# A change to a kernel

A Trainium2 kernel in raw Bass. Each change is traced through the code before it is run; then its result is given, and at the end why.

## The inputs

The reference program's inputs, by name, type and shape:

~~~text
x: float32 [64, 256, 256]
ctx_1024: float32 [64, 77, 256]
mask_BxSxS2_ik0: int32 [64, 256, 77]
g_xattn: float32 [1]
g_ffn: float32 [1]
L0_xattn_W: float32 [256, 256]
L0_xattn_b: float32 [256]
L0_ffn_weight: float32 [256, 256]
~~~

## The kernel

This version passes the check below.

~~~python
from contextlib import ExitStack
import concourse.bass as bass
from concourse import mybir
F32 = mybir.dt.float32
F32R = mybir.dt.float32r
I32 = mybir.dt.int32
ALU = mybir.AluOpType
ACT = mybir.ActivationFunctionType
AX = mybir.AxisListType
P = 128
B = 32
N = 8
R = 4
AHEAD = 5
EPS = 1e-5
ROOT = 16.0
NEG = -1e9
DMA = 16
def flamingo_block(nc: bass.Bass, x: bass.AP, ctx: bass.AP, mask: bass.AP, g_xattn: bass.AP,
                   g_ffn: bass.AP, w_q: bass.AP, b_q: bass.AP, w_ffn: bass.AP, out: bass.AP):
    NB, S, D = x.shape
    K = ctx.shape[1]
    T = S // P
    C = D // P
    assert ROOT * ROOT == D and T == 2 and C == 2 and K <= P and NB % N == 0 and 2 * C * K <= 512 and T * D <= 512
    x_rows = x.rearrange("b (p j) d -> b p j d", j=T)
    out_rows = out.rearrange("b (p j) d -> b p j d", j=T)
    mask_pairs = mask.rearrange("b (p j) k -> p b j k", j=T)
    ctx_keys = ctx.rearrange("b k d -> k b d")
    G = P // B
    H = -(-2 * K // B)
    ctx_cols = ctx.rearrange("b k (i e) -> i (b k) e", i=G)
    wq_rows = w_q.rearrange("(p c) i -> p c i", c=C)
    with ExitStack() as stack:
        def sb(name, shape, dt=F32):
            return stack.enter_context(nc.sbuf_tensor(name, shape, dt))
        def ps(name, shape):
            return stack.enter_context(nc.psum_tensor(name, shape, F32))
        def sem(name):
            return stack.enter_context(nc.semaphore(name))
        ident = sb("ident", [P, P])
        ident_r = sb("ident_r", [P, P], F32R)
        wq_raw = sb("wq_raw", [P, C, D])
        wq_c = sb("wq_c", [P, C, D])
        wf_raw = sb("wf_raw", [P, C, D])
        wf_neg = sb("wf_neg", [P, C, D])
        wf_sign = sb("wf_sign", [P, C, D])
        wf_c = sb("wf_c", [P, C, D])
        wf_t = sb("wf_t", [P, C, D], F32R)
        row_sum = sb("row_sum", [P, 2 * C])
        row_mean = sb("row_mean", [P, 2 * C])
        bq_col = sb("bq_col", [P, C])
        g_raw = sb("g_raw", [P, 2])
        g_tanh = sb("g_tanh", [P, 2])
        gate_ffn = sb("gate_ffn", [P, T])
        minus_half = sb("minus_half", [P, 2, T])
        eps = sb("eps", [P, 2, T])
        one = sb("one", [P, 1])
        first_exp = sb("first_exp", [P, 1])
        wq_copy = sb("wq_copy", [P, D])
        x_in = sb("x_in", [P, N, T, D])
        mask_in = sb("mask_in", [P, N, T, K], I32)
        ctx_v = sb("ctx_v", [K, N, D])
        ctx_sq = sb("ctx_sq", [P, 2, H, B, C])
        ctx_t = sb("ctx_t", [P, 2, C, H * B])
        m_sb = sb("m_sb", [P, C, R, K])
        xs = sb("xs", [P, R, T, D])
        xs_r = sb("xs_r", [P, 2, T, D], F32R)
        x_t = sb("x_t", [P, 2, C, S])
        neg_mask = sb("neg_mask", [P, 2, T, K])
        neg_l = sb("neg_l", [P, 2, T, K])
        neg_max = sb("neg_max", [P, R, T])
        prob = sb("prob", [P, 2, T, K])
        prob_sum = sb("prob_sum", [P, R, T])
        recip = sb("recip", [P, R, T])
        p_t = sb("p_t", [K, 2, S])
        x1 = sb("x1", [P, R, T, D])
        x1_hi = sb("x1_hi", [P, 2, C, S], F32R)
        x1_lo = sb("x1_lo", [P, 2, C, S], F32R)
        st = sb("st", [P, R, 2, T, 3])
        ve = sb("ve", [P, R, 2, T])
        rstd = sb("rstd", [P, R, 2, T])
        bias1 = sb("bias1", [P, R, T])
        c2 = sb("c2", [P, R, T])
        ffn_scaled = sb("ffn_scaled", [P, 2, D])
        y = sb("y", [P, R, T, D])
        xt_ps = ps("xt_ps", [P, C, S])
        ctx_ps = ps("ctx_ps", [P, 512])
        l_ps = ps("l_ps", [P, 512])
        pt_ps = ps("pt_ps", [P, 512])
        pv_ps = ps("pv_ps", [P, T, D])
        x1t_ps = ps("x1t_ps", [P, C, S])
        ffn_ps = [ps(f"ffn_ps{j}", [P, 512]) for j in range(T)]
        wq_loaded = sem("wq_loaded")
        bq_loaded = sem("bq_loaded")
        gates_loaded = sem("gates_loaded")
        wf_loaded = sem("wf_loaded")
        ident_ready = sem("ident_ready")
        half_ready = sem("half_ready")
        ident_r_ready = sem("ident_r_ready")
        gate_ready = sem("gate_ready")
        tanh_ready = sem("tanh_ready")
        prep_step = sem("prep_step")
        wq_mean_done = sem("wq_mean_done")
        wq_sum_done = sem("wq_sum_done")
        wq_ready = sem("wq_ready")
        wf_ready = sem("wf_ready")
        wft_psum = sem("wft_psum")
        wft_ready = sem("wft_ready")
        x_loaded = [sem(f"x_loaded{r}") for r in range(N)]
        mask_loaded = [sem(f"mask_loaded{h}") for h in range(N // 2)]
        ctx_loaded = [sem(f"ctx_loaded{h}") for h in range(N // 2)]
        y_stored = [sem(f"y_stored{r}") for r in range(R)]
        stats1_done = sem("stats1_done")
        ve_done = sem("ve_done")
        rstd_done = sem("rstd_done")
        bias1_done = sem("bias1_done")
        xs0_done = sem("xs0_done")
        xs1_done = sem("xs1_done")
        xs_moved = [sem(f"xs_moved{i}") for i in range(2)]
        negmask_done = sem("negmask_done")
        xt_psum = sem("xt_psum")
        xt_done = sem("xt_done")
        xt_half_done = sem("xt_half_done")
        l_psum = sem("l_psum")
        logits_done = sem("logits_done")
        exp_done = sem("exp_done")
        pt_psum = sem("pt_psum")
        pt_done = sem("pt_done")
        recip_done = sem("recip_done")
        pv_psum = sem("pv_psum")
        x1_done = sem("x1_done")
        stats2_done = sem("stats2_done")
        c2_done = sem("c2_done")
        x1t_psum = sem("x1t_psum")
        hi_done = sem("hi_done")
        lo_done = sem("lo_done")
        ffn_psum = sem("ffn_psum")
        ffn_scaled_done = sem("ffn_scaled_done")
        y_done = sem("y_done")
        y_last_done = sem("y_last_done")
        sq_loaded = [sem(f"sq_loaded{h}") for h in range(2)]
        keys_psum = sem("keys_psum")
        keys_done = sem("keys_done")
        m_psum = sem("m_psum")
        m_done = sem("m_done")
        def at_least(eng, s, value):
            if not isinstance(value, int) or value > 0:
                eng.wait_ge(s, value)
        def landed(t0, n, ring=N):
            return t0 * (DMA // ring) + DMA * (n // ring + 1)
        def squares(t0, n):
            return not isinstance(t0, int) or 6 <= t0 + n < NB - 2
        def sq_landed(t0, n):
            return t0 * (G * DMA // 4) + G * DMA * (n // 4 - (n % 4 == 0))
        def norm1_at(n):
            return (n - 3) % R
        def norm2_at(n):
            return (n + 2) % R
        def moves(t0, n):
            return not isinstance(t0, int) or MOVE_FIRST <= t0 + n < MOVE_END
        def moved(t0, n):
            return t0 * (DMA // 2) + DMA * ((n - MOVE_FIRST) // 2 + 1)
        def exists(t0, n):
            return not isinstance(t0, int) or 0 <= t0 + n < NB
        FIRST = N
        LAST = NB - N
        END = NB + 3
        MOVE_FIRST = 6
        MOVE_END = NB - 4
        def pipeline(eng, slot, begin=0):
            for t in range(begin, FIRST):
                slot(t - t % N, t % N)
            with eng.Fori(FIRST // N, LAST // N) as group:
                for r in range(N):
                    slot(group * N, r)
            for t in range(LAST, END):
                slot(t - t % N, t % N)
        block = stack.enter_context(nc.Block())
        @block.sync
        def _(sp):
            def load_x(t0, n):
                sp.dma_start(x_in[:, n % N], x_rows[t0 + n]).then_inc(x_loaded[n % N], DMA)
            def load_mask(t0, n):
                i = n % N
                sp.dma_start(mask_in[:, i:i + 2],
                             mask_pairs[:, bass.ds(t0 + n, 2)]).then_inc(mask_loaded[i // 2], DMA)
            def load_ctx(t0, n):
                i = n % N
                sp.dma_start(ctx_v[:, i:i + 2],
                             ctx_keys[:, bass.ds(t0 + n, 2)]).then_inc(ctx_loaded[i // 2], DMA)
            def load_squares(t0, n):
                h = n // 2 % 2
                for i in range(G):
                    keys = ctx_cols[i][bass.ds((t0 + n) * K, H * B)].rearrange("(h s) e -> s h e", s=B)
                    sp.dma_start(ctx_sq[i * B:(i + 1) * B, h].rearrange("p h r c -> p h (r c)"),
                                 keys).then_inc(sq_loaded[h], DMA)
            def move_xs(t0, n):
                i = n % 2
                sp.wait_ge(xs0_done, t0 + n + 1)
                sp.wait_ge(xs1_done, t0 + n + 1)
                sp.dma_start(xs_r[:, i].bitcast(F32), xs[:, n % R]).then_inc(xs_moved[i], DMA)
            load_x(0, 0)
            load_ctx(0, 0)
            load_x(0, 1)
            load_x(0, 2)
            load_mask(0, 0)
            load_ctx(0, 2)
            load_x(0, 3)
            sp.dma_start(wf_raw[:], w_ffn.rearrange("(c p) i -> p c i", c=C)).then_inc(wf_loaded, DMA)
            load_x(0, 4)
            load_mask(0, 2)
            def slot(t0, r):
                t = t0 + r
                if moves(t0, r + 2):
                    move_xs(t0, r + 2)
                if exists(t0, r + AHEAD):
                    at_least(sp, x1_done, t - 2)
                    load_x(t0, r + AHEAD)
                if r % 2 == 0 and exists(t0, r + 4):
                    at_least(sp, pv_psum, t - 2)
                    at_least(sp, negmask_done, t - 2)
                    load_ctx(t0, r + 4)
                    load_mask(t0, r + 4)
                    if squares(t0, r + 4):
                        at_least(sp, keys_done, t + 2)
                        load_squares(t0, r + 4)
                if exists(t0, r - 3):
                    i = (r - 3) % R
                    sp.wait_ge(y_done, t - 2)
                    sp.wait_ge(y_last_done, t - 2)
                    sp.dma_start(out_rows[t - 3], y[:, i]).then_inc(y_stored[i], DMA)
            pipeline(sp, slot)
            for i in range(R):
                sp.wait_ge(y_stored[i], DMA * (NB // R))
        @block.gpsimd
        def _(pool):
            pool.memset(ident[:], 0.0).then_inc(ident_ready, 1)
            pool.memset(one[:], 1.0 / ROOT).then_inc(half_ready, 1)
            pool.memset(minus_half[:], -0.5).then_inc(half_ready, 1)
            pool.memset(eps[:], D * EPS).then_inc(half_ready, 1)
            pool.wait_ge(ident_ready, 1)
            pool.affine_select(out=ident[:], in_=ident[:], compare_op=ALU.not_equal, fill=1.0, base=0,
                               pattern=[[-1, P]], channel_multiplier=1).then_inc(ident_ready, 1)
            pool.wait_ge(half_ready, 3)
            def add_eps(i, kinds):
                pool.tensor_tensor(ve[:, i, kinds], st[:, i, kinds, :, 2], eps[:, kinds], ALU.add).then_inc(ve_done, 1)
            def power(i, kinds, k):
                pool.wait_ge(ve_done, k)
                pool.tensor_tensor(rstd[:, i, kinds], ve[:, i, kinds], minus_half[:, kinds],
                                   ALU.pow).then_inc(rstd_done, 1)
            def bias(n):
                i = norm1_at(n)
                for j in range(T):
                    ins = pool.tensor_scalar(bias1[:, n % R, j:j + 1], st[:, i, 0, j:j + 1, 1], -1.0,
                                             rstd[:, i, 0, j:j + 1], ALU.mult, ALU.mult)
                ins.then_inc(bias1_done, 1)
            def negmask(n):
                pool.tensor_scalar(neg_mask[:, n % 2], mask_in[:, n % N], -1.0, NEG, ALU.add,
                                   ALU.mult).then_inc(negmask_done, 1)
            def norm1(n):
                pool.wait_ge(stats1_done, n + 1)
                add_eps(norm1_at(n), slice(0, 1))
                power(norm1_at(n), slice(0, 1), n + 1)
            def norm1_scaled(n):
                norm1(n)
                pool.wait_ge(rstd_done, n + 1)
                bias(n)
            norm1(0)
            norm1(1)
            pool.wait_ge(mask_loaded[0], DMA)
            negmask(0)
            negmask(1)
            norm1_scaled(2)
            norm1_scaled(3)
            pool.wait_ge(mask_loaded[1], DMA)
            pool.wait_ge(logits_done, 1)
            negmask(2)
            norm1_scaled(4)
            def last_sum(t0, n):
                i = n % R
                pool.wait_ge(ffn_scaled_done, t0 + n + 1)
                if exists(t0, n - R):
                    pool.wait_ge(y_stored[i], landed(t0, n - R, R))
                pool.tensor_tensor(y[:, i, T - 1], ffn_scaled[:, n % 2], x1[:, i, T - 1],
                                   ALU.add).then_inc(y_last_done, 1)
            def mask_there(t0, n):
                pool.wait_ge(mask_loaded[n % N // 2], landed(t0, n))
                pool.wait_ge(logits_done, t0 + n - 1)
            def slot(t0, r):
                t = t0 + r
                kinds = slice(0 if exists(t0, r + 3) else 1, 2 if exists(t0, r - 2) else 1)
                late = isinstance(t, int) and t == 2
                if late:
                    mask_there(t0, r + 1)
                    negmask(r + 1)
                    pool.wait_ge(gate_ready, 2)
                if exists(t0, r + 3):
                    pool.wait_ge(stats1_done, t + 4)
                if exists(t0, r - 2):
                    pool.wait_ge(stats2_done, t - 1)
                if kinds.start < kinds.stop:
                    add_eps(r % R, kinds)
                    power(r % R, kinds, t + 4)
                    pool.wait_ge(rstd_done, t + 4)
                if exists(t0, r - 2):
                    pool.tensor_tensor(c2[:, (r - 2) % R], rstd[:, r % R, 1], gate_ffn[:],
                                       ALU.mult).then_inc(c2_done, 1)
                if exists(t0, r + 3):
                    bias(r + 3)
                if exists(t0, r + 1) and not late:
                    mask_there(t0, r + 1)
                if exists(t0, r - 3):
                    last_sum(t0, r - 3)
                if exists(t0, r + 1) and not late:
                    negmask(r + 1)
            pipeline(pool, slot, 2)
        @block.scalar
        def _(act):
            def scale_rows(t0, n):
                act.wait_ge(bias1_done, t0 + n - 1)
                act.wait_ge(x_loaded[n % N], landed(t0, n))
                at_least(act, xt_psum, t0 + n - 3)
                for j, done in enumerate((xs0_done, xs1_done)):
                    act.activation(xs[:, n % R, j], x_in[:, n % N, j], ACT.Identity,
                                   scale=rstd[:, norm1_at(n), 0, j:j + 1],
                                   bias=bias1[:, n % R, j:j + 1]).then_inc(done, 1)
            def keys_step(pair, count):
                act.wait_ge(keys_psum, count)
                act.activation(ctx_t[:, pair, :, 0:2 * K], ctx_ps[:, 0:C * 2 * K].rearrange("p (c k) -> p c k", c=C),
                               ACT.Copy).then_inc(keys_done, 2)
            def m_step(c, pair, count, psum=ctx_ps):
                act.wait_ge(m_psum, count)
                act.activation(m_sb[:, c, 2 * pair:2 * pair + 2],
                               psum[:, 0:2 * K].rearrange("p (b k) -> p b k", b=2),
                               ACT.Copy, scale=-ROOT).then_inc(m_done, 1)
            def transposed_half(n):
                act.wait_ge(xt_psum, n + 1)
                act.activation(x_t[:, n, 0], xt_ps[:, 0], ACT.Identity, bias=one[:]).then_inc(xt_done, 1)
            act.dma_start(wq_raw[:], wq_rows).then_inc(wq_loaded, DMA)
            act.dma_start(bq_col[:], b_q.rearrange("(p c) -> p c", c=C)).then_inc(bq_loaded, DMA)
            act.wait_ge(half_ready, 3)
            act.activation(first_exp[:], one[:], ACT.Exp)
            act.dma_start(g_raw[:, 0:1], g_xattn.partition_broadcast(P)).then_inc(gates_loaded, DMA)
            act.dma_start(g_raw[:, 1:2], g_ffn.partition_broadcast(P)).then_inc(gates_loaded, DMA)
            act.wait_ge(wq_loaded, DMA)
            act.activation(wq_copy[:], wq_raw[:, 1], ACT.Copy,
                           accum_out=row_sum[:, 1:2]).then_inc(wq_sum_done, 1)
            keys_step(0, 1)
            act.wait_ge(wq_mean_done, C)
            act.activation(wq_c[:, 1], wq_raw[:, 1], ACT.Identity, bias=row_mean[:, 1:2]).then_inc(wq_ready, 1)
            m_step(0, 0, 1)
            m_step(1, 0, 2, pt_ps)
            transposed_half(0)
            def exps(t0, n):
                act.wait_ge(logits_done, t0 + n + 1)
                at_least(act, pt_psum, t0 + n - 1)
                for j in range(T):
                    ins = act.activation(prob[:, n % 2, j], neg_l[:, n % 2, j], ACT.Exp, scale=-1.0,
                                         bias=neg_max[:, n % R, j:j + 1],
                                         accum_out=prob_sum[:, n % R, j:j + 1])
                ins.then_inc(exp_done, 1)
            def transposed_p(t0, n):
                act.wait_ge(pt_psum, t0 + n + 1)
                at_least(act, pv_psum, t0 + n - 1)
                act.activation(p_t[:, n % 2], pt_ps[0:K, 0:S], ACT.Copy,
                               scale=g_tanh[0:K, 0:1]).then_inc(pt_done, 1)
            def transposed_x(t0, n):
                act.wait_ge(xt_psum, t0 + n + 1)
                at_least(act, l_psum, t0 + n - 1)
                act.activation(x_t[:, n % 2], xt_ps[:], ACT.Identity, bias=one[:]).then_inc(xt_done, 1)
            def scaled_ffn(t0, n):
                act.wait_ge(c2_done, t0 + n + 1)
                act.wait_ge(ffn_psum, t0 + n + 1)
                at_least(act, y_last_done, t0 + n - 1)
                act.activation(ffn_scaled[:, n % 2], ffn_ps[T - 1][:, 0:D], ACT.Copy,
                               scale=c2[:, n % R, T - 1:T]).then_inc(ffn_scaled_done, 1)
            def high(t0, n):
                act.wait_ge(x1t_psum, t0 + n + 1)
                at_least(act, ffn_psum, t0 + n - 1)
                act.activation(x1_hi[:, n % 2], x1t_ps[:], ACT.Copy).then_inc(hi_done, 1)
            transposed_half(1)
            exps(0, 0)
            keys_step(1, 2)
            act.wait_ge(gates_loaded, 2 * DMA)
            act.activation(g_tanh[:], g_raw[:], ACT.Tanh).then_inc(tanh_ready, 1)
            scale_rows(0, 2)
            act.wait_ge(tanh_ready, 1)
            transposed_p(0, 0)
            transposed_x(0, 2)
            exps(0, 1)
            m_step(0, 1, 3)
            m_step(1, 1, 4, ffn_ps[1])
            scale_rows(0, 3)
            def slot(t0, r):
                t = t0 + r
                second = isinstance(t, int) and t == 2
                third = isinstance(t, int) and t == 3
                if exists(t0, r - 1):
                    transposed_p(t0, r - 1)
                if second:
                    high(t0, 0)
                    act.wait_ge(wft_psum, 1)
                    for i in range(C):
                        ins = act.activation(wf_t[:, i], ffn_ps[i][:, 0:D], ACT.Copy)
                    ins.then_inc(wft_ready, 1)
                if r % 2 == 0 and exists(t0, r + 2) and not squares(t0, r + 2):
                    keys_step((r // 2 + 1) % 2, 3 if t < 4 else 4)
                if second:
                    scale_rows(t0, 4)
                if exists(t0, r + 1):
                    transposed_x(t0, r + 1)
                if third:
                    high(t0, 1)
                if exists(t0, r - 3):
                    scaled_ffn(t0, r - 3)
                if exists(t0, r - 2) and not second and not third:
                    high(t0, r - 2)
                if third:
                    scale_rows(t0, 5)
                if exists(t0, r):
                    exps(t0, r)
                if r % 2 == 0 and exists(t0, r + 2):
                    m_step(0, (r // 2 + 1) % 2, t + 3)
                if r % 2 == 1 and exists(t0, r + 1):
                    m_step(1, (r // 2 + 1) % 2, t + 3)
                if exists(t0, r + 3) and not second:
                    scale_rows(t0, r + 3)
            pipeline(act, slot, 2)
        @block.vector
        def _(dve):
            def moments(src, i, k, kind, done):
                dve.bn_stats(st[:, k, kind].rearrange("p j s -> p (j s)"),
                             src[:, i].rearrange("p j d -> p d j")).then_inc(done, 1)
            def stats1(t0, n):
                dve.wait_ge(x_loaded[n % N], landed(t0, n))
                at_least(dve, bias1_done, t0 + n - 5)
                moments(x_in, n % N, norm1_at(n), 0, stats1_done)
            step = [0]
            def prepared(ins):
                step[0] += 1
                ins.then_inc(prep_step, 1)
                return step[0]
            def scale_rows(n):
                i = norm1_at(n)
                dve.wait_ge(rstd_done, n + 1)
                for j, done in enumerate((xs0_done, xs1_done)):
                    dve.tensor_scalar(xs[:, n, j], x_in[:, n, j], st[:, i, 0, j:j + 1, 1],
                                      rstd[:, i, 0, j:j + 1], ALU.subtract, ALU.mult).then_inc(done, 1)
            def transposed_half(n):
                dve.wait_ge(xt_psum, n + 1)
                dve.tensor_scalar(x_t[:, n, 1], ffn_ps[0][:, 0:S], 1.0 / ROOT, None, ALU.add).then_inc(xt_half_done, 1)
            stats1(0, 0)
            dve.wait_ge(ident_ready, 2)
            dve.tensor_copy(ident_r[:], ident[:]).then_inc(ident_r_ready, 1)
            dve.wait_ge(wq_loaded, DMA)
            dve.wait_ge(prep_step, prepared(dve.tensor_reduce(row_sum[:, 0:1], wq_raw[:, 0], AX.X, ALU.add)))
            dve.wait_ge(bq_loaded, DMA)
            dve.wait_ge(wq_sum_done, 1)
            for c in range(C):
                dve.tensor_scalar(row_mean[:, c:c + 1], row_sum[:, c:c + 1], bq_col[:, c:c + 1], -1.0 / D,
                                  ALU.subtract, ALU.mult).then_inc(wq_mean_done, 1)
            dve.wait_ge(wq_mean_done, C)
            dve.tensor_scalar(wq_c[:, 0], wq_raw[:, 0], row_mean[:, 0:1], None, ALU.add).then_inc(wq_ready, 1)
            stats1(0, 1)
            scale_rows(0)
            transposed_half(0)
            scale_rows(1)
            stats1(0, 2)
            def signs():
                dve.wait_ge(wf_loaded, DMA)
                dve.wait_ge(prep_step, prepared(dve.tensor_scalar(wf_neg[:], wf_raw[:], 0.0, None, ALU.is_lt)))
                return prepared(dve.scalar_tensor_tensor(out=wf_sign[:], in0=wf_raw[:], scalar=0.0, in1=wf_neg[:],
                                                         op0=ALU.is_gt, op1=ALU.subtract))
            def sign_sums(k):
                dve.wait_ge(prep_step, k)
                return prepared(dve.tensor_reduce(row_sum[:, C:2 * C], wf_sign[:], AX.X, ALU.add))
            def centred_signs(k):
                dve.wait_ge(prep_step, k)
                dve.wait_ge(prep_step, prepared(dve.tensor_scalar(row_mean[:, C:2 * C], row_sum[:, C:2 * C],
                                                                  1.0 / D, None, ALU.mult)))
                for c in range(C):
                    ins = dve.tensor_scalar(wf_c[:, c], wf_sign[:, c], row_mean[:, C + c:C + c + 1], None,
                                            ALU.subtract)
                ins.then_inc(wf_ready, 1)
                dve.wait_ge(tanh_ready, 1)
                for j in range(T):
                    dve.tensor_scalar(gate_ffn[:, j:j + 1], g_tanh[:, 1:2], ROOT, None, ALU.mult).then_inc(gate_ready, 1)
            def logits_there(t):
                dve.wait_ge(l_psum, t + 1)
                dve.wait_ge(negmask_done, t + 1)
            def prob_recip(t0, n):
                dve.wait_ge(exp_done, t0 + n + 1)
                dve.reciprocal(recip[:, n % R], prob_sum[:, n % R]).then_inc(recip_done, 1)
            def logits(n):
                for j in range(T):
                    ins = dve.tensor_tensor_reduce(out=neg_l[:, n % 2, j], in0=l_ps[:, j * K:(j + 1) * K],
                                                   in1=neg_mask[:, n % 2, j], scale=1.0, scalar=3.0e38,
                                                   op0=ALU.add, op1=ALU.min,
                                                   accum_out=neg_max[:, n % R, j:j + 1])
                ins.then_inc(logits_done, 1)
            def residual1(t0, n):
                i = n % R
                dve.wait_ge(pv_psum, t0 + n + 1)
                dve.wait_ge(recip_done, t0 + n + 1)
                at_least(dve, y_last_done, t0 + n - 3)
                for j in range(T):
                    ins = dve.scalar_tensor_tensor(out=x1[:, i, j], in0=pv_ps[:, j], scalar=recip[:, i, j:j + 1],
                                                   in1=x_in[:, n % N, j], op0=ALU.mult, op1=ALU.add)
                ins.then_inc(x1_done, 1)
            def first_sum(t0, n):
                i = n % R
                dve.wait_ge(ffn_psum, t0 + n + 1)
                dve.wait_ge(c2_done, t0 + n + 1)
                if exists(t0, n - R):
                    dve.wait_ge(y_stored[i], landed(t0, n - R, R))
                dve.scalar_tensor_tensor(out=y[:, i, 0], in0=ffn_ps[0][:, 0:D], scalar=c2[:, i, 0:1], in1=x1[:, i, 0],
                                         op0=ALU.mult, op1=ALU.add).then_inc(y_done, 1)
            def stats2(t0, n):
                dve.wait_ge(x1_done, t0 + n + 1)
                at_least(dve, ve_done, t0 + n + 2)
                moments(x1, n % R, norm2_at(n), 1, stats2_done)
            def low(t0, n):
                dve.wait_ge(hi_done, t0 + n + 1)
                dve.tensor_tensor(x1_lo[:, n % 2], x1t_ps[:], x1_hi[:, n % 2].bitcast(F32),
                                  ALU.subtract).then_inc(lo_done, 1)
            logits_there(0)
            logits(0)
            transposed_half(1)
            stats1(0, 3)
            logits_there(1)
            logits(1)
            signs_step = signs()
            prob_recip(0, 0)
            sums_step = sign_sums(signs_step)
            residual1(0, 0)
            centred_signs(sums_step)
            stats1(0, 4)
            def slot(t0, r):
                t = t0 + r
                late = isinstance(t, int) and t == 2
                if exists(t0, r - 2) and not late:
                    stats2(t0, r - 2)
                if exists(t0, r + 4) and not late:
                    stats1(t0, r + 4)
                if exists(t0, r):
                    logits_there(t)
                if exists(t0, r - 1) and not late:
                    prob_recip(t0, r - 1)
                if exists(t0, r):
                    logits(r)
                if late:
                    stats1(t0, 5)
                if exists(t0, r - 3):
                    first_sum(t0, r - 3)
                if exists(t0, r - 2):
                    low(t0, r - 2)
                if late:
                    stats2(t0, 0)
                    prob_recip(t0, 1)
                if exists(t0, r - 1):
                    residual1(t0, r - 1)
                if late:
                    stats1(t0, 6)
                if r % 2 == 1 and exists(t0, r + 3) and squares(t0, r + 3):
                    h = (r + 3) // 2 % 2
                    dve.wait_ge(sq_loaded[h], sq_landed(t0, r + 3))
                    dve.wait_ge(m_psum, t + 1)
                    dve.transpose(ctx_t[:, h].rearrange("p c (h s) -> p h c s", s=B),
                                  ctx_sq[:, h].rearrange("p h r c -> p h c r")).then_inc(keys_done, 2)
            pipeline(dve, slot, 2)
        @block.tensor
        def _(pe):
            def keys_step(n):
                for c in range(C):
                    for b in range(2):
                        at = (c * 2 + b) * K
                        ins = pe.transpose(ctx_ps[:, at:at + K],
                                           ctx_v[:, n + b].rearrange("k (p c) -> k c p", c=C)[:, c],
                                           ident[0:K, 0:K])
                ins.then_inc(keys_psum, 1)
            def pair_keys(t0, n):
                pe.wait_ge(ctx_loaded[n % N // 2], landed(t0, n))
                pe.wait_ge(m_done, t0 + n)
                keys_step(n % N)
            def m_step(c, pair, keys, count, psum=ctx_ps):
                pe.wait_ge(keys_done, keys)
                if psum is ctx_ps:
                    at_least(pe, m_done, count - 1)
                for o in range(C):
                    ins = pe.matmul(psum[:, 0:2 * K], wq_c[:, o, c * P:(c + 1) * P], ctx_t[:, pair, o, 0:2 * K],
                                    start=(o == 0), stop=(o == C - 1))
                ins.then_inc(m_psum, 1)
            def warm_up(n):
                for _ in range(n):
                    pe.transpose(x1t_ps[:, 0, 0:P], ident[:], ident[:])
            def transpose_halves(n):
                pe.wait_ge(xs0_done, n + 1)
                pe.wait_ge(xs1_done, n + 1)
                for c, half in enumerate((xt_ps[:, 0], ffn_ps[0][:, 0:S])):
                    for j in range(T):
                        ins = pe.transpose(half[:, j * P:(j + 1) * P], xs[:, n, j, c * P:(c + 1) * P], ident[:])
                ins.then_inc(xt_psum, 1)
            def transpose_x(t0, n):
                if moves(t0, n):
                    pe.wait_ge(xs_moved[n % 2], moved(t0, n))
                else:
                    pe.wait_ge(xs0_done, t0 + n + 1)
                    pe.wait_ge(xs1_done, t0 + n + 1)
                at_least(pe, xt_done, t0 + n)
                for c in range(C):
                    for j in range(T):
                        if moves(t0, n):
                            ins = pe.transpose(xt_ps[:, c, j * P:(j + 1) * P].bitcast(F32R),
                                               xs_r[:, n % 2, j, c * P:(c + 1) * P], ident_r[:])
                        else:
                            ins = pe.transpose(xt_ps[:, c, j * P:(j + 1) * P],
                                               xs[:, n % R, j, c * P:(c + 1) * P], ident[:])
                ins.then_inc(xt_psum, 1)
            pe.wait_ge(ident_ready, 2)
            warm_up(16)
            pe.wait_ge(ctx_loaded[0], DMA)
            keys_step(0)
            warm_up(6)
            pe.wait_ge(wq_ready, C)
            m_step(0, 0, 2, 1)
            m_step(1, 0, 2, 2, pt_ps)
            def logits(n):
                for j in range(T):
                    for c in range(C):
                        ins = pe.matmul(l_ps[:, j * K:(j + 1) * K], x_t[:, n, c, j * P:(j + 1) * P],
                                        m_sb[:, c, n], start=(c == 0), stop=(c == C - 1))
                ins.then_inc(l_psum, 1)
            transpose_halves(0)
            warm_up(5)
            pe.wait_ge(ident_r_ready, 1)
            def transpose_p(t0, n):
                pe.wait_ge(exp_done, t0 + n + 1)
                at_least(pe, pt_done, t0 + n)
                for j in range(T):
                    ins = pe.transpose(pt_ps[0:K, j * P:(j + 1) * P], prob[:, n % 2, j], ident[:])
                ins.then_inc(pt_psum, 1)
            def values(t0, n):
                i = n % N
                pe.wait_ge(pt_done, t0 + n + 1)
                pe.wait_ge(ctx_loaded[i // 2], landed(t0, n))
                at_least(pe, x1_done, t0 + n)
                for j in range(T):
                    ins = pe.matmul(pv_ps[:, j], p_t[:, n % 2, j * P:(j + 1) * P], ctx_v[:, i],
                                    start=True, stop=True)
                ins.then_inc(pv_psum, 1)
            pe.wait_ge(xt_done, 1)
            pe.wait_ge(xt_half_done, 1)
            pe.wait_ge(m_done, 2)
            logits(0)
            transpose_halves(1)
            pair_keys(0, 2)
            warm_up(2)
            pe.wait_ge(xt_done, 2)
            pe.wait_ge(xt_half_done, 2)
            pe.wait_ge(logits_done, 1)
            logits(1)
            transpose_p(0, 0)
            warm_up(3)
            transpose_x(0, 2)
            m_step(0, 1, 4, 3)
            values(0, 0)
            m_step(1, 1, 4, 4, ffn_ps[1])
            def slot(t0, r):
                t = t0 + r
                late = isinstance(t, int) and t == 2
                if exists(t0, r + 1) and not late:
                    transpose_x(t0, r + 1)
                if exists(t0, r - 1):
                    transpose_p(t0, r - 1)
                if late:
                    warm_up(2)
                if r % 2 == 0 and exists(t0, r + 2) and not squares(t0, r + 2) and not late:
                    pair_keys(t0, r + 2)
                if exists(t0, r):
                    pe.wait_ge(xt_done, t + 1)
                    if r % 2 == 0:
                        pe.wait_ge(m_done, t + 2)
                    at_least(pe, logits_done, t)
                if exists(t0, r - 2):
                    pe.wait_ge(x1_done, t - 1)
                    at_least(pe, lo_done, t - 2)
                for j in range(T):
                    for c in range(C):
                        last = (j, c) == (T - 1, C - 1)
                        if exists(t0, r):
                            ins = pe.matmul(l_ps[:, j * K:(j + 1) * K],
                                            x_t[:, r % 2, c, j * P:(j + 1) * P], m_sb[:, c, r % R],
                                            start=(c == 0), stop=(c == C - 1))
                            if last:
                                ins.then_inc(l_psum, 1)
                        if exists(t0, r - 2):
                            ins = pe.transpose(x1t_ps[:, c, j * P:(j + 1) * P],
                                               x1[:, (r - 2) % R, j, c * P:(c + 1) * P], ident[:])
                            if last:
                                ins.then_inc(x1t_psum, 1)
                if late:
                    pe.wait_ge(wf_ready, 1)
                    for i in range(C):
                        for o in range(C):
                            ins = pe.transpose(ffn_ps[i][:, o * P:(o + 1) * P], wf_c[:, o, i * P:(i + 1) * P],
                                               ident[:])
                    ins.then_inc(wft_psum, 1)
                    pair_keys(t0, r + 2)
                if exists(t0, r - 1):
                    values(t0, r - 1)
                if late:
                    transpose_x(t0, r + 1)
                if r % 2 == 0 and exists(t0, r + 2):
                    m_step(0, (r // 2 + 1) % 2, t + 4, t + 3)
                if r % 2 == 1 and exists(t0, r + 1):
                    m_step(1, (r // 2 + 1) % 2, t + 3, t + 3)
                if exists(t0, r - 2):
                    pe.wait_ge(hi_done, t - 1)
                    at_least(pe, y_done, t - 2)
                    at_least(pe, ffn_scaled_done, t - 2)
                    if late:
                        pe.wait_ge(wft_ready, 1)
                    for n, part in enumerate((x1_hi, x1_lo)):
                        if n == 1:
                            pe.wait_ge(lo_done, t - 1)
                        for j in range(T):
                            for c in range(C):
                                ins = pe.matmul(ffn_ps[j][:, 0:D], part[:, r % 2, c, j * P:(j + 1) * P],
                                                wf_t[:, c], start=(n == 0 and c == 0),
                                                stop=(n == 1 and c == C - 1))
                    ins.then_inc(ffn_psum, 1)
            pipeline(pe, slot, 2)
_INS = ["x", "ctx_1024", "mask_BxSxS2_ik0", "g_xattn", "g_ffn", "L0_xattn_W", "L0_xattn_b", "L0_ffn_weight"]
def kernel(**inputs):
    import numpy as _np
    import concourse.bacc as _bacc
    from concourse import mybir as _mybir
    from concourse.bass_utils import run_bass_kernel_spmd as _run
    nc = _bacc.Bacc("TRN2", target_bir_lowering=False, num_devices=1)
    arrays, args = {}, []
    for name in _INS:
        a = _np.ascontiguousarray(inputs[name])
        arrays[f"in_{name}_dram"] = a
        args.append(nc.dram_tensor(f"in_{name}_dram", a.shape, _mybir.dt.from_np(a.dtype), kind="ExternalInput").ap())
    out = nc.dram_tensor("out_0_dram", inputs["x"].shape, _mybir.dt.float32, kind="ExternalOutput").ap()
    flamingo_block(nc, *args, out)
    r = _run(nc, [arrays], core_ids=[0])
    return r.results[0]["out_0_dram"]
~~~

## The check

Each version is built for the chip and then run in the instruction-level simulator with its race detector on. The run must end, and the outputs must be finite and agree with the reference within bounds. A version can fail by a data race, a semaphore race, a deadlock, NaN or inf, wrong values, a read of memory that it has not written, or a refusal by the build. The simulator fills memory that was never written with NaN and refuses most reads of bytes that still belong to an earlier tile.

## Change 1, to the kernel above

~~~diff
--- before.py
+++ after.py
@@ -55,8 +55,8 @@
         gate_ffn = sb("gate_ffn", [P, T])
         minus_half = sb("minus_half", [P, 2, T])
         eps = sb("eps", [P, 2, T])
-        one = sb("one", [P, 1])
-        first_exp = sb("first_exp", [P, 1])
+        one = sb("one", [P, T])
+        first_exp = sb("first_exp", [P, T])
         wq_copy = sb("wq_copy", [P, D])
         x_in = sb("x_in", [P, N, T, D])
         mask_in = sb("mask_in", [P, N, T, K], I32)
@@ -80,7 +80,8 @@
         st = sb("st", [P, R, 2, T, 3])
         ve = sb("ve", [P, R, 2, T])
         rstd = sb("rstd", [P, R, 2, T])
-        bias1 = sb("bias1", [P, R, T])
+        mr1 = sb("mr1", [P, R, T])
+        shift1 = sb("shift1", [P, R, T])
         c2 = sb("c2", [P, R, T])
         ffn_scaled = sb("ffn_scaled", [P, 2, D])
         y = sb("y", [P, R, T, D])
@@ -114,7 +115,8 @@
         stats1_done = sem("stats1_done")
         ve_done = sem("ve_done")
         rstd_done = sem("rstd_done")
-        bias1_done = sem("bias1_done")
+        mr1_done = sem("mr1_done")
+        shift1_done = sem("shift1_done")
         xs0_done = sem("xs0_done")
         xs1_done = sem("xs1_done")
         xs_moved = [sem(f"xs_moved{i}") for i in range(2)]
@@ -189,9 +191,9 @@
                 i = n % N
                 sp.dma_start(ctx_v[:, i:i + 2],
                              ctx_keys[:, bass.ds(t0 + n, 2)]).then_inc(ctx_loaded[i // 2], DMA)
-            def load_squares(t0, n):
+            def load_squares(t0, n, groups):
                 h = n // 2 % 2
-                for i in range(G):
+                for i in groups:
                     keys = ctx_cols[i][bass.ds((t0 + n) * K, H * B)].rearrange("(h s) e -> s h e", s=B)
                     sp.dma_start(ctx_sq[i * B:(i + 1) * B, h].rearrange("p h r c -> p h (r c)"),
                                  keys).then_inc(sq_loaded[h], DMA)
@@ -222,9 +224,11 @@
                     at_least(sp, negmask_done, t - 2)
                     load_ctx(t0, r + 4)
                     load_mask(t0, r + 4)
-                    if squares(t0, r + 4):
-                        at_least(sp, keys_done, t + 2)
-                        load_squares(t0, r + 4)
+                if r % 2 == 0 and exists(t0, r + 6) and squares(t0, r + 6):
+                    at_least(sp, keys_done, t + 4 if not isinstance(t, int) or t >= 4 else 0)
+                    load_squares(t0, r + 6, range(1))
+                if r % 2 == 1 and exists(t0, r + 5) and squares(t0, r + 5):
+                    load_squares(t0, r + 5, range(1, G))
                 if exists(t0, r - 3):
                     i = (r - 3) % R
                     sp.wait_ge(y_done, t - 2)
@@ -249,12 +253,12 @@
                 pool.wait_ge(ve_done, k)
                 pool.tensor_tensor(rstd[:, i, kinds], ve[:, i, kinds], minus_half[:, kinds],
                                    ALU.pow).then_inc(rstd_done, 1)
-            def bias(n):
+            def shift(n):
                 i = norm1_at(n)
-                for j in range(T):
-                    ins = pool.tensor_scalar(bias1[:, n % R, j:j + 1], st[:, i, 0, j:j + 1, 1], -1.0,
-                                             rstd[:, i, 0, j:j + 1], ALU.mult, ALU.mult)
-                ins.then_inc(bias1_done, 1)
+                pool.tensor_tensor(mr1[:, n % R], st[:, i, 0, :, 1], rstd[:, i, 0], ALU.mult).then_inc(mr1_done, 1)
+            def shift_end(n, k):
+                pool.wait_ge(mr1_done, k)
+                pool.tensor_tensor(shift1[:, n % R], one[:], mr1[:, n % R], ALU.subtract).then_inc(shift1_done, 1)
             def negmask(n):
                 pool.tensor_scalar(neg_mask[:, n % 2], mask_in[:, n % N], -1.0, NEG, ALU.add,
                                    ALU.mult).then_inc(negmask_done, 1)
@@ -265,7 +269,8 @@
             def norm1_scaled(n):
                 norm1(n)
                 pool.wait_ge(rstd_done, n + 1)
-                bias(n)
+                shift(n)
+                shift_end(n, n - 1)
             norm1(0)
             norm1(1)
             pool.wait_ge(mask_loaded[0], DMA)
@@ -303,11 +308,13 @@
                     add_eps(r % R, kinds)
                     power(r % R, kinds, t + 4)
                     pool.wait_ge(rstd_done, t + 4)
+                if exists(t0, r + 3):
+                    shift(r + 3)
                 if exists(t0, r - 2):
                     pool.tensor_tensor(c2[:, (r - 2) % R], rstd[:, r % R, 1], gate_ffn[:],
                                        ALU.mult).then_inc(c2_done, 1)
                 if exists(t0, r + 3):
-                    bias(r + 3)
+                    shift_end(r + 3, t + 2)
                 if exists(t0, r + 1) and not late:
                     mask_there(t0, r + 1)
                 if exists(t0, r - 3):
@@ -318,13 +325,13 @@
         @block.scalar
         def _(act):
             def scale_rows(t0, n):
-                act.wait_ge(bias1_done, t0 + n - 1)
+                act.wait_ge(shift1_done, t0 + n - 1)
                 act.wait_ge(x_loaded[n % N], landed(t0, n))
                 at_least(act, xt_psum, t0 + n - 3)
                 for j, done in enumerate((xs0_done, xs1_done)):
                     act.activation(xs[:, n % R, j], x_in[:, n % N, j], ACT.Identity,
                                    scale=rstd[:, norm1_at(n), 0, j:j + 1],
-                                   bias=bias1[:, n % R, j:j + 1]).then_inc(done, 1)
+                                   bias=shift1[:, n % R, j:j + 1]).then_inc(done, 1)
             def keys_step(pair, count):
                 act.wait_ge(keys_psum, count)
                 act.activation(ctx_t[:, pair, :, 0:2 * K], ctx_ps[:, 0:C * 2 * K].rearrange("p (c k) -> p c k", c=C),
@@ -336,7 +343,7 @@
                                ACT.Copy, scale=-ROOT).then_inc(m_done, 1)
             def transposed_half(n):
                 act.wait_ge(xt_psum, n + 1)
-                act.activation(x_t[:, n, 0], xt_ps[:, 0], ACT.Identity, bias=one[:]).then_inc(xt_done, 1)
+                act.activation(x_t[:, n, 0], xt_ps[:, 0], ACT.Identity, bias=one[:, 0:1]).then_inc(xt_done, 1)
             act.dma_start(wq_raw[:], wq_rows).then_inc(wq_loaded, DMA)
             act.dma_start(bq_col[:], b_q.rearrange("(p c) -> p c", c=C)).then_inc(bq_loaded, DMA)
             act.wait_ge(half_ready, 3)
@@ -368,7 +375,7 @@
             def transposed_x(t0, n):
                 act.wait_ge(xt_psum, t0 + n + 1)
                 at_least(act, l_psum, t0 + n - 1)
-                act.activation(x_t[:, n % 2], xt_ps[:], ACT.Identity, bias=one[:]).then_inc(xt_done, 1)
+                act.activation(x_t[:, n % 2], xt_ps[:], ACT.Copy).then_inc(xt_done, 1)
             def scaled_ffn(t0, n):
                 act.wait_ge(c2_done, t0 + n + 1)
                 act.wait_ge(ffn_psum, t0 + n + 1)
@@ -434,7 +441,7 @@
                              src[:, i].rearrange("p j d -> p d j")).then_inc(done, 1)
             def stats1(t0, n):
                 dve.wait_ge(x_loaded[n % N], landed(t0, n))
-                at_least(dve, bias1_done, t0 + n - 5)
+                at_least(dve, mr1_done, t0 + n - 5)
                 moments(x_in, n % N, norm1_at(n), 0, stats1_done)
             step = [0]
             def prepared(ins):
~~~

### Trace

1. The diff in order.
- `one` and `first_exp` go from [P, 1] to [P, T].
- `bias1` becomes `mr1` and `shift1`, each [P, R, T], with semaphores `mr1_done` and `shift1_done`.
- `load_squares` takes `groups`. Group 0 of pair r+6 is issued at even slots, groups 1..3 of pair r+5 at odd slots, with the `keys_done` wait moved to t+4.
- Pool `bias` becomes `shift` (mr1 = mean·rstd) and `shift_end` (shift1 = one − mr1). `shift` now stands before the `c2` product.
- ACT `scale_rows` waits `shift1_done` and uses `shift1`. `transposed_half` uses `one[:, 0:1]`. `transposed_x` becomes a plain Copy.
- DVE `stats1` waits `mr1_done` in place of `bias1_done`.

2. `one`. The pool memset covers [P, 2] with 1/16. The pool waits `half_ready` 3 before any `shift_end`, and ACT waits the same before `first_exp` and `transposed_half`. `first_exp` is [P, 2], matching its input. The activation bias stays [P, 1] by the slice.

3. Is 1/16 added exactly once per row? Rows 0 and 1 are scaled by DVE `scale_rows` with subtract and mult, with no shift. Their halves then get `bias=one[:, 0:1]` on ACT and `1.0 / ROOT` on DVE. Rows 2, 3, 4, 5 and later go through ACT `scale_rows`: x·rstd + 1/16 − mean·rstd. They then go through `transposed_x`, which no longer adds. `transposed_x` is called for row 2 in the prologue and r+1 ≥ 3 in slots, never for rows 0 or 1. `xs` has no other consumer than the transposes, directly or through `xs_r`. The operand order `one[:], mr1, ALU.subtract` gives one − mr1. The values agree up to rounding.

4. Operand legality. `st[:, i, 0, :, 1]` is [P, 2] with step 3, `rstd[:, i, 0]` is [P, 2], `mr1[:, n % R]` is [P, 2]. All are SBUF fp32, so the pool touches no PSUM. No surviving line names `bias1`, `bias1_done` or `bias(`.

5. Counts of `mr1_done`. `shift(2)` gives 1, and `shift_end(2, 1)` waits 1. Rows 3 and 4 wait 2 and 3. Slot 2 runs `shift(5)`, count 4, with k = t+2 = 4. Slot 8 runs row 11, count 10, k = 10. The last is t = NB−4: row NB−1, count NB−2, k = NB−2. The wait also covers the pool read-after-write, for which the Trainium skill's GPSIMD engine reference asks a completion wait when cores differ. ACT waits `shift1_done` n−1: row 2 waits 1, row 5 waits 4. These match.

6. Can `stats1(n)` overwrite `st` before `shift(n-4)` has read it? `norm1_at(n)` equals `norm1_at(n-4)`, and the wait is `mr1_done` n−5, the count of `shift(n-4)`. Row 6 waits 1, which is `shift(2)`. Rows 4 and 5 wait nothing, but their slots held rows 0 and 1, whose pool reads precede the `rstd_done` waits of DVE `scale_rows`. `shift_end` reads no `st`, so the earlier signal suffices. Variance reads lie before `rstd_done`, which `shift` follows.

7. Can the pool overwrite `shift1[(t+3) % R]` while ACT reads row t−1? Pool slot t first waits `stats2_done` t−1. That follows `x1_done` t−1, `pv_psum` t−1 and `values(t-2)` in PE slot t−1. There PE has already run `transpose_x(t)`, needing xs of row t, hence also `scale_rows(t-1)`. In the late slot the order differs: pool slot 3 overwrites the slot of row 2, and `values(1)` in PE slot 2 follows `transpose_x(0, 2)`, so row 2 is read. Pool slot 2 writes row 5 over slot 1, which has no earlier ACT reader. The `rstd` reuse and the `mr1` reuse (`shift_end(n-4)` finished before `shift1_done` fed ACT) are covered by the same chain. Moving `shift` ahead of `c2` leaves it behind the pool waits on `stats1_done`, `stats2_done` and `rstd_done`.

8. First squares loads. SP slot 0: r+6 = 6, `squares` is true, the wait value is 0, group 0 of pair 6 goes into h = 1. Slot 1: r+5 = 6, groups 1..3. Slot 2: pair 8, h = 0, no wait; slot 3 the rest. Are both halves unused then? Pairs 0, 2, 4 use `ctx_v`, so these are first writes. Slot 4: pair 10, h = 1, waits `keys_done` 8. Pairs 0, 2, 4, 6 add two each, so 8 means the transpose of pair 6 has finished. The odd-slot DMAs follow that wait in SP's program.

9. Middle and end. At t = 8 the pair is 14, the wait is 12, reached by pair 10, the same half. At t = 14 (t0 = 8, n = 14−8+6 = 12) the pair is 20, h = 12//2%2 = 0, and 20//2%2 = 0. The loop ends at t = NB−9: even NB−10 loads pair NB−4, odd NB−9 its remaining groups. At t = NB−8, pair NB−2 is refused by `squares`, as in DVE. Every pair 6..NB−4 gets all four groups once.

10. `sq_loaded` is shared by DMAs in flight. Pair 6 waits 64, pair 10 waits 128, pair 8 waits 64; pair 20 in the next group waits 16·16 + 0 = 256, the fourth pair of h = 0. Each is the full total of all issued DMAs, and pair n+4 is issued only after pair n's keys. Splitting the groups cannot let another pair fill a count; the Trainium skill's DMA page warns of exactly that mixing.

11. Does the stronger `keys_done` wait close a cycle? SP slot t waits for pair t+2, transposed at the end of DVE slot t−1. That needs squares issued in SP slots t−4 and t−3, and `m_psum` t. DVE slot t−1 needs x up to row t+3, loaded in SP slot t−2, and the store of row t−8 for its first sum. ACT and PE work up to there needs `move_xs` up to row t, issued before. The next SP wait, `y_done` t−2, is reached in DVE slot t anyway. No cycle appears.

12. `keys_done` is raised by ACT and DVE. Could the DVE raise for pair 6 stand in for ACT's pair 4? DVE slot 3 first waits `l_psum` 4, from PE slot 3, after PE slot 2 waited `keys_done` 6. The raises are ordered, so count 8 has one meaning.

13. Do removed SP waits (4 at t = 2, 6 at t = 4, and NB−6 at t = NB−8) protect anything else? `load_x` has its `x1_done` wait, `load_ctx` and `load_mask` have `pv_psum` and `negmask_done`. `move_xs(n)` over `xs_r[n % 2]` follows `scale_rows(n)`, which ACT issues after `transposed_x(n-2)` waited `xt_psum` n−1. Nothing leaned on them.

14. Weighing: no fault found. The riskiest new access is the early overwrite of `ctx_sq[:, h]`, two slots sooner; it is closed by `at_least(sp, keys_done, t + 4 ...)`, with first uses free. A pass is the forecast.

Verdict before the run: it passes the check (chance of passing: 92 in 100).

### Result

The version passed the check. It also gave the right result on a Trainium2 chip.

## Why change 1 passed

A near version failed with a data race:

~~~text
RaceCondition: Single-core race (core 0)
WRITE(ctx_sq) without proper synchronization with prior op READ(ctx_sq) which is DVE instruction #58, but this WRITE is only synchronized with DVE instructions through #54. The current op is SDMA packets on HWDGE queue of SP (qSPDynamicHW) engines 0,1,2,3,4,5,6,7,8,9,10,11,12,13,14,15 (#31 on engine 0).
Prior Instruction I-1654 : DVE StreamTranspose out=[dt.float32@ctx_t_set+320:[[640, 128], [32, 5], [160, 2], [1, 32]]] in=[dt.float32@ctx_sq_set+320:[[640, 128], [64, 5], [1, 2], [2, 32]]]  update:S[keys_done]+=2
[cut]
~~~

From that version to this one:

~~~diff
--- before.py
+++ after.py
@@ -226,5 +226,5 @@
                     load_mask(t0, r + 4)
                 if r % 2 == 0 and exists(t0, r + 6) and squares(t0, r + 6):
-                    at_least(sp, keys_done, t + 4 if not isinstance(t, int) or t > 4 else 0)
+                    at_least(sp, keys_done, t + 4 if not isinstance(t, int) or t >= 4 else 0)
                     load_squares(t0, r + 6, range(1))
                 if r % 2 == 1 and exists(t0, r + 5) and squares(t0, r + 5):
~~~

The place easiest to break is the reuse of half 1 of `ctx_sq`. In slot 4 SP starts pair 10 into the half that held pair 6. DVE transposes pair 6 at the end of its slot 3. The guard is `at_least(sp, keys_done, t + 4 if not isinstance(t, int) or t >= 4 else 0)`. At t = 4 it waits for 8, and pairs 0, 2, 4 and 6 add two each, so the transpose has completed. The slot 5 copies of groups 1 to 3 stand behind the same wait. At t = 0 and t = 2 a value of 0 is enough, because pairs 6 and 8 are the first writes of their halves.

The near version has `t > 4`, so t = 4 gets 0 and no wait. Its message shows the read as `StreamTranspose` of `ctx_sq_set+320` (half 1), DVE #58, while the write is ordered only through #54. The message prints no pair number, but the two versions differ only in the wait of slot 4, so the race is pair 6's transpose against a pair 10 load. The deciding rule comes from the code and the message: a DMA that overwrites a buffer which another engine reads needs its issuer to wait for the completion of the last read. The Trainium skill's DMA page agrees that semaphore waits happen on the issuing sequencer.

The trace in hindsight. Step 8 decided it: it counted `keys_done` 8 at slot 4 and found no earlier use at slots 0 and 2. Steps 9 and 10 carried the recount through the loop and the end, and their numbers hold.

Step 13 is wrong in listing among the "removed SP waits" the item "6 at t = 4". That wait was raised to 8, as step 8 itself says. Only the waits at t = 2 and t = NB−8 went away.

Step 14's "two slots sooner" is true of group 0 only; groups 1 to 3 go one slot sooner.

The pass settles for the simulator the doubts on a cycle (step 11) and on `shift1` reuse (step 7). The right chip result agrees. No step rested on left-out lines.

To carry over. When a DMA prefetch into a two-half buffer is moved earlier and its first waits are skipped, find the first slot that reuses a half, and check that the skip ends there with a count that includes the last read of that half.
